# A change to a kernel

A Trainium2 kernel in Tile for eight cores. Each change is traced through the code before it is run; then its result is given, and at the end why.

## The inputs

From the reference program:

~~~python
kernel_name = 'mk_macaron_d1_jaxref_r2_cab18e'
~~~

The reference program's inputs, by name, type and shape, before any split over the cores:

~~~text
L0_attn_inp: bfloat16 [4, 2048, 512]
L0_attn_W_in: bfloat16 [512, 2048]
L0_attn_conv_w: bfloat16 [4, 1, 1024]
L0_attn_conv_b: bfloat16 [1024]
L0_attn_W_x: bfloat16 [1024, 32]
L0_attn_W_dt: bfloat16 [1024, 1024]
L0_attn_b_dt: bfloat16 [1024]
L0_attn_W_out: bfloat16 [1024, 512]
L0_attn_A: bfloat16 [1024, 16]
L0_attn_D: bfloat16 [1024]
L0_ffn_W_r: bfloat16 [512, 512]
L0_ffn_W_k: bfloat16 [512, 512]
L0_ffn_W_v: bfloat16 [512, 512]
L0_ffn_mu_r: bfloat16 [512]
L0_ffn_mu_k: bfloat16 [512]
~~~

## The kernel

This version passes the check below.

~~~python
import numpy as np
import concourse.bass as bass
import concourse.tile as tile
from concourse import mybir
from concourse.libnrt import PhysicalAddress, get_dma_mask_from_physical, logical_to_physical_core_id
from concourse.kernels.custom_comms.operand import DstId, remote_transfer
F32 = mybir.dt.float32
BF16 = mybir.dt.bfloat16
ACT = mybir.ActivationFunctionType
ALU = mybir.AluOpType
DR = bass.MemoryType.DRAM
PS = bass.MemoryType.PSUM
T = 2048
FCH = [(0, 512), (512, 512), (1024, 512), (1536, 256), (1792, 256)]
MCH = [(0, 384), (384, 512), (896, 512), (1408, 384), (1792, 256)]
NF, NM = len(FCH), len(MCH)
def y_pieces(c):
    s, n = MCH[c]
    out = []
    for f, (fs, fn) in enumerate(FCH):
        h = fn // 2
        for r in range(2):
            a, b = max(s, fs + r * h), min(s + n, fs + r * h + h)
            if a < b:
                out.append((f, r, a - s, a - fs - r * h, b - a))
    return out
NS = 16
def input_shard_spec():
    return {
        "L0_attn_inp": (("core_a", "core_b"), None, None),
        "L0_attn_conv_w": (None, None, "hbm"),
        "L0_attn_conv_b": ("hbm",),
        "L0_attn_W_dt": (None, "hbm"),
        "L0_attn_b_dt": ("hbm",),
        "L0_attn_A": ("hbm", None),
        "L0_attn_D": ("hbm",),
    }
def kernel(tc, ins, outs):
    K(tc, ins, outs).run()
class K:
    def __init__(self, tc, ins, outs):
        self.tc, self.nc, self.ins, self.out = tc, tc.nc, ins, outs[0]
    def run(self):
        tc, nc = self.tc, self.nc
        from contextlib import ExitStack
        with ExitStack() as st:
            pool = lambda name, bufs, **k: st.enter_context(tc.tile_pool(name=name, bufs=bufs, **k))
            self.cst = pool("cst", 1)
            self.w = pool("work", 2)
            self.dram = pool("dram", 1, space=DR)
            self.pm = {"A": pool("pmA", 2, space=PS), "B": pool("pmB", 2, space=PS)}
            self.pb = pool("pb", 3, space=PS)
            self.py = pool("py", 1, space=PS)
            self.pid = nc.sync.partition_id()
            self.r = self.pid % 2
            d = self.dram
            self.xh_d = [d.tile([128, 4, FCH[f][1]], BF16, name=f"xh{f}") for f in range(NF)]
            self.u_d = [d.tile([2, 128, 4 * n], BF16, name=f"ud{c}") for c, (s, n) in enumerate(MCH)]
            self.y_d = [d.tile([2, 128, 4, n // 2], BF16, name=f"yd{f}") for f, (s, n) in enumerate(FCH)]
            self.h_d = [d.tile([128, 4], BF16, name=f"hd{c}") for c in range(NF)]
            self.o_d = [d.tile([8, 128, (n // 256) * 512], BF16, name=f"od{c}") for c, (s, n) in enumerate(FCH)]
            self.res_d = [d.tile([n // 2, 512], F32, name=f"res{f}") for f, (s, n) in enumerate(FCH)]
            self.ct_d = [d.tile([NS, n], BF16, name=f"ctd{c}") for c, (s, n) in enumerate(MCH)]
            shared = [t[:] for t in self.xh_d + self.u_d + self.y_d + self.h_d + self.o_d]
            nsem = NF + NM + NM + NF + NF
            with tc.collective(replica_groups=[list(range(8))], shared_outs=shared, sems=nsem) as cc:
                self.cc = cc
                sems = list(cc.sems)
                take = lambda k: [sems.pop(0) for _ in range(k)]
                self.s_x, self.s_u, self.s_y, self.s_h, self.s_o = take(NF), take(NM), take(NM), take(NF), take(NF)
                with tc.manual_schedule(engines={mybir.EngineType.Activation, mybir.EngineType.PE, mybir.EngineType.DVE, mybir.EngineType.Pool, mybir.EngineType.SP}):
                    self.body()
    LA, LB, LY = 5, 2, 7
    RATE = 1900
    def body(self):
        self.st, self.fin_x, self.fin_y = {}, set(), set()
        self.events, self.now, self.acc = [], 0, 0.0
        self.cols = self.credit = 0
        c = self.consts_f()
        next(c)
        self.q = {"A": [c, self.consts_m()], "B": [self.F1(0, "B")]}
        self.wait = {"A": 0, "B": 0}
        while self.q["B"]:
            self.credit = 1 << 20
            self.tick()
        while self.q["A"]:
            self.credit = 1 << 20
            self.tick()
        self.halo_send0()
        self.q = {"A": [self.M(0, "A")], "B": [self.F1(1, "B")]}
        while self.q["A"]:
            self.tick()
        self.q["A"] = [self.M(c, "A") for c in range(1, NM)] + [self.F2(NF - 2, "A")]
        self.q["B"] += [self.F1(f, "B") for f in range(2, NF)] + [self.F2(f, "B") for f in range(NF - 2)]
        self.q["C"], self.wait["C"] = [self.F2(NF - 1, "C")], 0
        items = [(c, ct, si) for c in range(NM) for ct in range(4) for si in range(NS)]
        for it in items[:self.LA]:
            self.exp(it)
        for it in items[:self.LB]:
            self.bv(it)
        for k, it in enumerate(items):
            if k + self.LA < len(items):
                self.exp(items[k + self.LA])
            if k + self.LB < len(items):
                self.bv(items[k + self.LB])
            self.item(it)
            self.acc += (MCH[it[0]][1] + 50) / 562
            while self.acc >= 1:
                self.acc -= 1
                self.tick()
        while any(self.q.values()) or self.events:
            self.credit = 1 << 20
            self.tick()
    def at(self, lag, fn):
        self.events.append((self.now + lag, fn))
    def tick(self):
        self.now += 1
        due = [e for e in self.events if e[0] <= self.now]
        self.events = [e for e in self.events if e[0] > self.now]
        for _, fn in due:
            fn()
        self.credit = min(self.credit + self.RATE, max(self.credit, 2 * self.RATE))
        go = self.credit > 0
        self.cols = 0
        for k in self.q:
            self.wait[k] -= 1
            q = self.q[k]
            if self.wait[k] > 0 or not go:
                continue
            while q:
                try:
                    self.wait[k] = next(q[0]) or 1
                    break
                except StopIteration:
                    q.pop(0)
        self.credit -= self.cols
    def mul(self, out, lhsT, rhs, n, **k):
        self.nc.tensor.matmul(out, lhsT, rhs, **k)
        self.cols += n
    def need(self, c):
        n = 0
        while c not in self.st:
            n += 1
            self.tick()
        if n:
            print("chunk", c, "late by", n)
    def pair_send(self, sem, make):
        tc, cc = self.tc, self.cc
        for arm in tc.SwitchCoreId([mybir.EngineType.Pool], n=128):
            me = arm.pa.phys
            rank = arm.logical % 2
            tr = []
            for dst_rank in range(2):
                sds = make(rank, dst_rank)
                pa = PhysicalAddress.from_phys((me & ~1) | ((me & 1) ^ rank ^ dst_rank))
                for i, sd in enumerate(sds):
                    e = 8 // len(sds)
                    tr.append(remote_transfer(
                        dst_ids=[DstId(rid=pa.rid, pnc=pa.pnc)],
                        dma_engine_mask=((1 << e) - 1) << (8 * dst_rank + e * i),
                        remote_sem=(sem[dst_rank] if isinstance(sem, tuple) else sem).sem,
                        src=sd[0], dst=sd[1]))
            if tr:
                cc.remote_dma_fused(tr)
    def consts_f(self):
        nc, c, ins, w = self.nc, self.cst, self.ins, self.w
        r = self.r
        self.x0 = self.f1_load(0)
        wn = {}
        for nm in ("r", "k", "v"):
            wn[nm] = w.tile([128, 4, 512], BF16, tag="h4", name="wnat", bufs=4)
            nc.sync.dma_start(wn[nm][:], ins["L0_ffn_W_" + nm][:, :].rearrange("(a p) c -> p a c", p=128))
        idf = w.tile([128, 128], F32, tag="x1", name="idf", bufs=1)
        nc.scalar.dma_start(idf[:], nc.inline_tensor(np.eye(128, dtype=np.float32), name="ident_f")[:])
        def vec(name, k, dt=F32, eng=nc.sync):
            t = c.tile([128, k], BF16, name=name + "_b")
            eng.dma_start(t[:], ins[name][:].rearrange("(k p) -> p k", p=128))
            t2 = c.tile([128, k], F32, name=name + "_f")
            nc.vector.tensor_copy(t2[:], t[:])
            return t2
        self.vec = vec
        H = 8
        hx = w.tile([H, 512], BF16, tag="lno", name="hx", bufs=2)
        nc.vector.memset(hx[:], 0.0)
        self.mh = c.tile([128, 4], F32, name="mh")
        nc.vector.memset(self.mh[:], -0.5)
        inp = ins["L0_attn_inp"]
        for f, (fs, fn) in enumerate(FCH):
            h = fn // 2
            row = r * (h - 1) if f == 0 else r * h + (fs - 1)
            nc.sync.dma_start(hx[f:f + 1, :], inp[0, bass.ds(row, 1), :])
        self.idb = c.tile([128, 128], BF16, name="idb")
        nc.vector.tensor_copy(self.idb[:], idf[:])
        rm = c.tile([128, 1], F32, name="rmask")
        rtab = nc.inline_tensor(np.repeat(np.arange(8) % 2, 128).astype(np.float32).reshape(8, 128, 1), name="rtab")
        nc.sync.dma_start(rm[:], rtab[bass.ds(self.pid, 1), :, :].rearrange("a p f -> (a p) f"))
        self.rmask = rm
        mu = {"r": vec("L0_ffn_mu_r", 4, eng=nc.scalar), "k": vec("L0_ffn_mu_k", 4, eng=nc.scalar)}
        self.fw = {}
        def prep(nm):
            if nm == "v":
                wt = c.tile([128, 4, 512], BF16, name="wvT")
                self.fw[nm] = wt
            else:
                w1 = c.tile([128, 4, 512], BF16, name=f"w{nm}1")
                w2 = c.tile([128, 4, 512], BF16, name=f"w{nm}2")
                self.fw[nm] = (w1, w2)
                om = c.tile([128, 4], F32, name=f"om{nm}")
                nc.vector.tensor_scalar(om[:], mu[nm][:], -1.0, 1.0, ALU.mult, ALU.add)
            for k in range(4):
                ps = self.pm["A"].tile([128, 512], BF16, tag="mm", name="psT") if k % 2 else self.pb.tile([128, 512], BF16, tag="b", name="psT")
                for a in range(4):
                    nc.tensor.transpose(ps[:, a * 128:(a + 1) * 128], wn[nm][:, a, k * 128:(k + 1) * 128], self.idb[:])
                if nm == "v":
                    if k % 2:
                        nc.vector.tensor_scalar(wt[:, k, :], ps[:], 0.25, None, ALU.mult)
                    else:
                        nc.scalar.activation(wt[:, k, :], ps[:], ACT.Copy, scale=0.25)
                else:
                    nc.vector.tensor_scalar(w1[:, k, :], ps[:], mu[nm][:, k:k + 1], None, ALU.mult)
                    nc.scalar.activation(w2[:, k, :], ps[:], ACT.Identity, scale=om[:, k:k + 1])
        self.rs0 = self.ln_stats([self.x0[:, i, :] for i in range(FCH[0][1] // 256)])
        prep("r")
        hxn = self.ln_apply(hx[:], self.ln_stats([hx[:]], H), 0, H)
        ps = self.pm["A"].tile([128, 512], BF16, tag="mm", name="psT")
        for k in range(4):
            nc.tensor.transpose(ps[:, k * H:(k + 1) * H], hxn[0:H, k * 128:(k + 1) * 128], self.idb[0:H, 0:H])
        self.f1halo = c.tile([128, 4, H], BF16, name="f1halo")
        nc.vector.tensor_copy(self.f1halo[:].rearrange("p k f -> p (k f)"), ps[:, 0:4 * H])
        nc.vector.tensor_scalar(self.f1halo[:, :, 0], self.f1halo[:, :, 0], self.rmask[:], None, ALU.mult)
        yield 1
        yield 2
        prep("k")
        yield 2
        prep("v")
        yield 1
    def consts_m(self):
        nc, c, ins, r, vec = self.nc, self.cst, self.ins, self.r, self.vec
        def mat(t, src):
            nc.sync.dma_start(t[:], src)
            return t
        Win = ins["L0_attn_W_in"]
        self.wx_in = mat(c.tile([128, 4, 512], BF16, name="winx"), Win[:, bass.ds(r * 512, 512)].rearrange("(k p) m -> p k m", p=128))
        self.wz_in = mat(c.tile([128, 4, 512], BF16, name="winz"), Win[:, bass.ds(r * 512 + 1024, 512)].rearrange("(k p) m -> p k m", p=128))
        self.wdt = mat(c.tile([128, 8, 512], BF16, name="wdt"), ins["L0_attn_W_dt"][:, :].rearrange("(k p) m -> p k m", p=128))
        self.wxp = mat(c.tile([128, 8, 32], BF16, name="wxp"), ins["L0_attn_W_x"][:, :].rearrange("(k p) m -> p k m", p=128))
        self.wout = mat(c.tile([128, 8, 512], BF16, name="wout"), ins["L0_attn_W_out"][:, :].rearrange("(k p) m -> p k m", p=128))
        yield 1
        ab = mat(c.tile([128, 4, NS], BF16, name="Ab"), ins["L0_attn_A"][:, :].rearrange("(k p) s -> p k s", p=128))
        yield 1
        self.A = c.tile([128, 4, NS], F32, name="Af")
        nc.vector.tensor_copy(self.A[:], ab[:])
        self.bdt = vec("L0_attn_b_dt", 4)
        self.cb = vec("L0_attn_conv_b", 4)
        Df = vec("L0_attn_D", 4)
        cwb = c.tile([128, 4, 4], BF16, name="cwb")
        for j in range(4):
            nc.sync.dma_start(cwb[:, j, :], ins["L0_attn_conv_w"][j, 0, :].rearrange("(k p) -> p k", p=128))
        cw = c.tile([128, 4, 4], F32, name="cw")
        nc.vector.tensor_copy(cw[:], cwb[:])
        self.cdiag = c.tile([128, 4, 4, 128], BF16, name="cdiag")
        self.ddiag = c.tile([128, 4, 128], BF16, name="ddiag")
        for ct in range(4):
            for j in range(4):
                nc.vector.tensor_scalar(self.cdiag[:, ct, j, :], self.idb[:], cw[:, j, ct:ct + 1], None, ALU.mult)
            yield 1
            nc.vector.tensor_scalar(self.ddiag[:, ct, :], self.idb[:], Df[:, ct:ct + 1], None, ALU.mult)
        yield 1
        self.carry = c.tile([128, 4, NS], F32, name="carry")
        nc.vector.memset(self.carry[:], 0.0)
        self.xhalo = c.tile([128, 4, 4], BF16, name="xhalo")
        self.zero4 = c.tile([128, 4], BF16, name="zero4")
        nc.vector.memset(self.zero4[:], 0.0)
    def ln_stats(self, xs, p=128):
        nc, w = self.nc, self.w
        k = len(xs)
        mv = w.tile([128, 2, 2], F32, tag="mv", name="mv")
        for i, x in enumerate(xs):
            bs = w.tile([128, 6], F32, tag="bs", name="bs")
            nc.vector.bn_stats(bs[0:p, :], x)
            nc.vector.bn_aggr(mv[0:p, i, :], bs[0:p, :])
        nm = w.tile([128, 4], F32, tag="nm", name="nm")
        nc.vector.tensor_scalar(nm[0:p, 0:k], mv[0:p, 0:k, 1], 1e-5, None, ALU.add)
        nc.vector.tensor_scalar(nm[0:p, 2:2 + k], mv[0:p, 0:k, 0], -1.0, None, ALU.mult)
        rs = w.tile([128, 4], F32, tag="rs", name="rs", bufs=4)
        nc.gpsimd.tensor_tensor(rs[0:p, 0:k], nm[0:p, 0:k], self.mh[0:p, 0:k], ALU.pow)
        nc.gpsimd.tensor_tensor(rs[0:p, 2:2 + k], nm[0:p, 2:2 + k], rs[0:p, 0:k], ALU.mult)
        return rs
    def ln_apply(self, x, rs, i, p=128):
        o = self.w.tile([128, 512], BF16, tag="lno", name="lno", bufs=2)
        self.nc.scalar.activation(o[0:p, :], x, ACT.Identity, bias=rs[0:p, 2 + i:3 + i], scale=rs[0:p, i:i + 1])
        return o
    def mm(self, Q, dt=F32):
        if Q == "C":
            return self.pb.tile([128, 512], dt, tag="b", name="mmC")
        return self.pm[Q].tile([128, 512], dt, tag="mm", name="mm" + Q)
    def transpose_to(self, Q, dst3, src):
        nc = self.nc
        ps = self.mm(Q, BF16)
        for k in range(4):
            nc.tensor.transpose(ps[:, k * 128:(k + 1) * 128], src[:, k * 128:(k + 1) * 128], self.idb[:])
        self.cols += 512
        self.at(1, lambda: nc.scalar.activation(dst3, ps[:].rearrange("p (k t) -> p k t", k=4), ACT.Copy))
    def norm_T(self, Q, xs, dst, rs=None, post=None):
        if rs is None:
            rs = self.ln_stats(xs)
            yield 5
        os = [self.ln_apply(x, rs, i) for i, x in enumerate(xs)]
        yield 2
        for i, o in enumerate(os):
            self.transpose_to(Q, dst(i), o)
            if post:
                post(i, o)
            yield 1
        yield 1
    def ffn(self, Q, xT, h, fin, kab=dict(tag="ka", bufs=1), thb=dict(tag="th", bufs=2)):
        nc, w = self.nc, self.w
        nt = h // 128
        wr1, wr2 = self.fw["r"]
        ths = []
        def tanh(th, ps):
            self.at(1, lambda: nc.scalar.activation(th[:], ps[:], ACT.Tanh, scale=0.5))
        for i in range(nt):
            ps = self.mm(Q)
            for k in range(4):
                self.mul(ps[:], xT[:, k, 1 + 128 * i:129 + 128 * i], wr1[:, k, :], 512, start=(k == 0), stop=False)
                self.mul(ps[:], xT[:, k, 128 * i:128 + 128 * i], wr2[:, k, :], 512, start=False, stop=(k == 3))
                if k == 1:
                    yield 1
            th = w.tile([128, 512], BF16, name="th", **thb)
            tanh(th, ps)
            ths.append(th)
            yield 1
        ka = w.tile([128, 4, 256], BF16, name="ka", **kab)
        wk1, wk2 = self.fw["k"]
        def relu2(m, ps):
            kr = w.tile([128, 256], BF16, tag="kr", name="kr", bufs=1)
            nc.scalar.activation(kr[:, 0:h], ps[:, 0:h], ACT.Relu)
            nc.scalar.activation(ka[:, m, 0:h], kr[:, 0:h], ACT.Square)
        for m in range(4):
            ps = self.mm(Q)
            for k in range(4):
                self.mul(ps[:, 0:h], wk1[:, k, m * 128:(m + 1) * 128], xT[:, k, 1:1 + h], h, start=(k == 0), stop=False)
                self.mul(ps[:, 0:h], wk2[:, k, m * 128:(m + 1) * 128], xT[:, k, 0:h], h, start=False, stop=(k == 3))
            self.at(1, lambda m=m, ps=ps: relu2(m, ps))
            yield 1
        yield 1
        for i in range(nt):
            ps = self.mm(Q)
            for m in range(4):
                self.mul(ps[:], ka[:, m, 128 * i:128 * i + 128], self.fw["v"][:, m, :], 512, start=(m == 0), stop=(m == 3))
            self.at(2, lambda i=i, ps=ps: fin(i, ths[i], ps))
            yield 1
        yield 2
    def f1_load(self, f):
        fs, fn = FCH[f]
        h = fn // 2
        x = self.w.tile([128, 2, 512], BF16, tag="f1x", name="f1x", bufs=1)
        inp = self.ins["L0_attn_inp"]
        self.nc.sync.dma_start(x[:, 0:h // 128, :], inp[0, bass.ds(self.r * h + fs, h), :].rearrange("(i p) d -> p i d", p=128))
        return x
    def F1(self, f, Q):
        nc, w = self.nc, self.w
        h = FCH[f][1] // 2
        nt = h // 128
        if f == 0:
            x = self.x0
        else:
            x = self.f1_load(f)
            yield 4
        xT = w.tile([128, 4, 257], BF16, tag="xT", name="xT", bufs=1)
        nc.vector.tensor_copy(xT[:, :, 0], self.f1halo[:, :, f])
        yield from self.norm_T(Q, [x[:, i, :] for i in range(nt)], lambda i: xT[:, :, 1 + 128 * i:129 + 128 * i], rs=self.rs0 if f == 0 else None)
        x1s = [w.tile([128, 512], F32, tag="x3", name="x1", bufs=2) for i in range(nt)]
        def fin(i, th, ps):
            nc.vector.scalar_tensor_tensor(x1s[i][:], th[:], 1.0, ps[:], ALU.add, ALU.mult)
            nc.gpsimd.tensor_tensor(x1s[i][:], x1s[i][:], x[:, i, :], ALU.add)
        yield from self.ffn(Q, xT, h, fin)
        yield 4
        x2T = w.tile([128, 4, h], BF16, tag=f"x2T{h}", name="x2T", bufs=1)
        def post(i, o):
            nc.gpsimd.tensor_tensor(x1s[i][:], x1s[i][:], o[:], ALU.add)
            nc.sync.dma_start(self.res_d[f][128 * i:128 * i + 128, :], x1s[i][:])
        yield from self.norm_T(Q, [x[:] for x in x1s], lambda i: x2T[:, :, 128 * i:128 * i + 128], post=post)
        yield 1
        xh = self.xh_d[f]
        self.pair_send(self.s_x[f], lambda rank, dr: [(x2T[:], xh[:, :, rank * h:rank * h + h])])
        self.cc.wait_inc(self.s_x[f], 16, acquire=[xh[:]])
        self.fin_x.add(f)
        print("F1", f, "end", self.now)
        yield 1
    def load_xh(self, dst, lo, hi):
        for f, (fs, fn) in enumerate(FCH):
            a, b = max(lo, fs), min(hi, fs + fn)
            if a < b:
                self.nc.sync.dma_start(dst[:, :, a - lo:b - lo], self.xh_d[f][:, :, a - fs:b - fs])
    def M(self, c, Q):
        nc, w = self.nc, self.w
        s, n = MCH[c]
        nb = n // 128
        first, last = c == 0, c == NM - 1
        lo, hi = (0 if first else s + 2), min(T, s + n + 2)
        nn = hi - lo
        off = lo - s
        while not all(f in self.fin_x for f, (fs, fn) in enumerate(FCH) if fs < hi):
            yield 1
        print("M", c, "start", self.now)
        yield 3
        xm = w.tile([128, 4, 516], BF16, tag="ua", name="xm", bufs=1)
        self.load_xh(xm, s, hi)
        yield 4
        base = 1 if first else 3
        xss = []
        def evx(ct, xs, ps):
            nc.scalar.activation(xs[:, base:base + nn], ps[:, 0:nn], ACT.Copy)
        def halo(ct, xs):
            if not last:
                nc.vector.tensor_copy(self.xhalo[:, ct, 0:3], xs[:, n:n + 3])
        for ct in range(4):
            xs = w.tile([128, 516], BF16, tag="xs", name="xs", bufs=4)
            if first:
                nc.vector.memset(xs[:, 0:1], 0.0)
            else:
                nc.vector.tensor_copy(xs[:, 0:3], self.xhalo[:, ct, 0:3])
            if last:
                nc.vector.memset(xs[:, base + nn:base + nn + 2], 0.0)
            ps = self.mm(Q)
            for k in range(4):
                self.mul(ps[:, 0:nn], self.wx_in[:, k, ct * 128:(ct + 1) * 128], xm[:, k, off:off + nn], nn, start=(k == 0), stop=(k == 3))
            self.at(1, lambda ct=ct, xs=xs, ps=ps: evx(ct, xs, ps))
            self.at(4, lambda ct=ct, xs=xs: halo(ct, xs))
            xss.append(xs)
            yield 1
        while c >= 2 and c - 2 not in self.fin_y:
            yield 1
        z = w.tile([128, 4, 512], BF16, tag="z", name="z")
        u = w.tile([128, 4, 512], BF16, tag="u", name="u")
        early = c <= 1
        def silu(t):
            nc.scalar.activation(t[:, :, 0:n], t[:, :, 0:n], ACT.Silu)
        for ct in range(4):
            ps = self.mm(Q)
            for j in range(4):
                self.mul(ps[:, 0:n], self.cdiag[:, ct, j, :], xss[ct][:, j:j + n], n, start=(j == 0), stop=(j == 3))
            if first:
                nc.scalar.activation(u[:, ct, 0:n], ps[:, 0:n], ACT.Silu, bias=self.cb[:, ct:ct + 1])
            else:
                self.at(1, lambda ct=ct, ps=ps: nc.scalar.activation(u[:, ct, 0:n], ps[:, 0:n], ACT.Identity, bias=self.cb[:, ct:ct + 1]))
            yield 1
        ud = self.u_d[c]
        def usend():
            self.pair_send(self.s_u[c], lambda rank, dr: [(u[:, k, 0:n], ud[rank, :, k * n:(k + 1) * n]) for k in range(4)])
            self.cc.wait_inc(self.s_u[c], 16, acquire=[ud[:]])
        if early:
            if not first:
                silu(u)
            yield 1
            usend()
        for ct in range(4):
            ps = self.mm(Q)
            for k in range(4):
                self.mul(ps[:, 0:n], self.wz_in[:, k, ct * 128:(ct + 1) * 128], xm[:, k, 0:n], n, start=(k == 0), stop=(k == 3))
            if first:
                nc.scalar.activation(z[:, ct, 0:n], ps[:, 0:n], ACT.Silu)
            else:
                self.at(1, lambda ct=ct, ps=ps: nc.scalar.activation(z[:, ct, 0:n], ps[:, 0:n], ACT.Copy))
            yield 1
        if not early:
            yield 1
            silu(u)
            silu(z)
            yield 1
            usend()
            yield 4
        ua = w.tile([128, 8, 512], BF16, tag="ua", name="ua", bufs=1)
        for rr in range(2):
            nc.sync.dma_start(ua[:, rr * 4:rr * 4 + 4, 0:n], ud[rr].rearrange("p (k t) -> p k t", k=4))
        yield 4
        ps = self.mm(Q)
        for k in range(8):
            self.mul(ps[0:2 * NS, 0:n], self.wxp[:, k, :], ua[:, k, 0:n], n, start=(k == 0), stop=(k == 7))
            if k == 3:
                yield 1
        bc = w.tile([2 * NS, 512], BF16, tag="bc", name="bc", bufs=1)
        yield 1
        nc.scalar.activation(bc[:, 0:n], ps[0:2 * NS, 0:n], ACT.Copy)
        bt = w.tile([128, 4, NS], F32, tag="bt", name="bt")
        delta = w.tile([128, 4, 512], BF16, tag="delta", name="delta")
        dB = []
        def btr():
            nc.sync.dma_start(self.ct_d[c][:], bc[NS:2 * NS, 0:n])
            ps = self.mm(Q, BF16)
            for tb in range(nb):
                nc.tensor.transpose(ps[:, tb * NS:(tb + 1) * NS], bc[0:NS, tb * 128:(tb + 1) * 128], self.idb[0:NS, 0:NS])
            self.at(1, lambda: nc.scalar.activation(bt[:, 0:nb, :], ps[:, 0:nb * NS].rearrange("p (b s) -> p b s", s=NS), ACT.Copy))
            for tb in range(nb):
                self.at(3 + 4 * tb if c else 2 + tb, lambda tb=tb: diag(tb))
        def diag(tb):
            db = w.tile([128, NS, 128], BF16, tag="dB", name="dB", bufs=8)
            nc.gpsimd.affine_select(out=db[:], in_=bt[:, tb, :].unsqueeze(2).to_broadcast([128, NS, 128]), pattern=[[0, NS], [1, 128]],
                                    base=0, channel_multiplier=-1, compare_op=ALU.is_equal, fill=0.0)
            dB.append(db)
        for ct in range(4):
            ps = self.mm(Q)
            for k in range(8):
                self.mul(ps[:, 0:n], self.wdt[:, k, ct * 128:(ct + 1) * 128], ua[:, k, 0:n], n, start=(k == 0), stop=(k == 7))
                if k == 3:
                    yield 1
            self.at(1, lambda ct=ct, ps=ps: nc.scalar.activation(delta[:, ct, 0:n], ps[:, 0:n], ACT.Identity, bias=self.bdt[:, ct:ct + 1]))
            yield 1
            if ct == 0:
                btr()
                yield 1
        yield 1
        if early and not first:
            silu(z)
        nc.scalar.activation(delta[:, :, 0:n], delta[:, :, 0:n], ACT.Softplus)
        yield 3
        vT = []
        def tr(ct):
            ps = self.mm(Q, BF16)
            for tb in range(nb):
                nc.tensor.transpose(ps[:, tb * 128:(tb + 1) * 128], v[:, ct, tb * 128:(tb + 1) * 128], self.idb[:])
            vt = w.tile([128, 512], BF16, tag="vT", name="vT", bufs=6)
            self.at(1, lambda: nc.scalar.activation(vt[:, 0:n], ps[:, 0:n], ACT.Copy))
            vT.append(vt)
        v = w.tile([128, 4, 512], BF16, tag="ua", name="v", bufs=1)
        nc.vector.tensor_tensor(v[:, :, 0:n], delta[:, :, 0:n], u[:, :, 0:n], ALU.mult)
        yield 1
        for ct in range(4):
            tr(ct)
            yield 1
        yield 1
        while len(dB) < nb:
            yield 1
        Cb = []
        for g in range(4):
            cb = w.tile([128, 4, 512], BF16, tag="Cb", name="Cb", bufs=6)
            nc.sync.dma_start(cb[:, :, 0:n], self.ct_d[c][4 * g:4 * g + 4, :].unsqueeze(0).to_broadcast([128, 4, n]))
            Cb.append(cb)
        print("M", c, "end", self.now)
        self.st[c] = dict(u=u, z=z, delta=delta, vT=vT, dB=dB, Cb=Cb)
        yield 1
    def exp(self, it):
        c, ct, si = it
        self.need(c)
        n = MCH[c][1]
        S = self.st[c]
        a = self.w.tile([128, 512], F32, tag="a", name="a", bufs=5)
        self.nc.scalar.activation(a[:, 0:n], S["delta"][:, ct, 0:n], ACT.Exp, scale=self.A[:, ct, si:si + 1])
        S["a", ct, si] = a
    def bv(self, it):
        c, ct, si = it
        S = self.st[c]
        b = self.pb.tile([128, 512], F32, tag="b", name="b")
        for tb in range(MCH[c][1] // 128):
            self.nc.tensor.matmul(b[:, tb * 128:(tb + 1) * 128], S["vT"][ct][:, tb * 128:(tb + 1) * 128], S["dB"][tb][:, si, :], start=True, stop=True)
        S["b", ct, si] = b
    def item(self, it):
        c, ct, si = it
        nc, w = self.nc, self.w
        n = MCH[c][1]
        S = self.st[c]
        g, q = si // 4, si % 4
        if q == 0:
            S["h4"] = w.tile([128, 4, 512], BF16, tag="h4", name="h4", bufs=4)
        h4 = S["h4"]
        init = 0.0 if c == 0 else self.carry[:, ct, si:si + 1]
        nc.vector.tensor_tensor_scan(h4[:, q, 0:n], S.pop(("a", ct, si))[:, 0:n], S.pop(("b", ct, si))[:, 0:n], init, ALU.mult, ALU.add)
        if q < 3:
            return
        if c < NM - 1:
            nc.gpsimd.tensor_copy(self.carry[:, ct, 4 * g:4 * g + 4], h4[:, :, n - 1])
        nc.gpsimd.tensor_tensor(h4[:, :, 0:n], h4[:, :, 0:n], S["Cb"][g][:, :, 0:n], ALU.mult)
        self.at(self.LY, lambda: self.ysum(c, ct, g, h4))
    def ysum(self, c, ct, g, h4):
        nc = self.nc
        n = MCH[c][1]
        S = self.st[c]
        if g == 0:
            S["y"] = self.py.tile([128, 512], F32, tag="y", name="yps")
        y = S["y"]
        for q in range(4):
            nc.tensor.matmul(y[:, 0:n], self.idb[:], h4[:, q, 0:n], start=(g == 0 and q == 0), stop=False)
        if g < 3:
            return
        nc.tensor.matmul(y[:, 0:n], self.ddiag[:, ct, :], S["u"][:, ct, 0:n], start=False, stop=True)
        self.at(2, lambda: self.gate(c, ct, y))
    def gate(self, c, ct, y):
        nc = self.nc
        n = MCH[c][1]
        z = self.st[c]["z"]
        nc.vector.tensor_tensor(z[:, ct, 0:n], y[:, 0:n], z[:, ct, 0:n], ALU.mult)
        if ct < 3:
            return
        self.at(2, lambda: self.ysend(c, z))
    def ysend(self, c, z):
        pcs = y_pieces(c)
        def mk(rank, dr):
            return [(z[:, k, a0:a0 + ln], self.y_d[f][rank, :, k, o:o + ln]) for (f, rk, a0, o, ln) in pcs if rk == dr for k in range(4)]
        self.pair_send(self.s_y[c], mk)
        self.cc.wait_inc(self.s_y[c], 16, acquire=[self.y_d[f][:] for f in sorted({p[0] for p in pcs})])
        self.fin_y.add(c)
        print("y", c, "sent", self.now)
        del self.st[c]
    def gather(self, sem, od, src):
        tc, cc = self.tc, self.cc
        for arm in tc.SwitchCoreId([mybir.EngineType.Pool], n=128):
            node = arm.pa.node_id
            base = arm.logical - arm.logical % 8
            phys = lambda r: logical_to_physical_core_id(base + r, node)
            mask = lambda r: 0x00FF if r == 0 else get_dma_mask_from_physical(phys(r), phys(0))
            rank = arm.logical % 8
            pa = PhysicalAddress.from_phys(phys(0), node_id=node)
            cc.remote_dma_fused([remote_transfer(dst_ids=[DstId(rid=pa.rid, pnc=pa.pnc)], dma_engine_mask=mask(rank),
                                                 remote_sem=sem.sem, src=src, dst=od[rank])])
            if rank == 0:
                cc.wait_inc(sem, sum(mask(r).bit_count() for r in range(8)), acquire=[od[:]])
    def halo_send0(self):
        z4 = self.zero4
        def mk(rank, dr):
            return [(z4[:], self.h_d[0][:])] if rank == dr == 0 else []
        self.pair_send((self.s_h[0], None), mk)
    def F2(self, f, Q):
        nc, w = self.nc, self.w
        s, n = FCH[f]
        h = n // 2
        nt = h // 128
        while not all(c in self.fin_y for c in range(NM) if MCH[c][0] < s + n):
            yield 1
        print("F2", f, "start", self.now)
        yield 5
        big = (lambda tag, bufs: dict(tag=tag, bufs=bufs)) if Q == "B" else (lambda tag, bufs: dict(tag="dB", bufs=8))
        ym = w.tile([128, 8, 256], BF16, name="ym", **big("ym", 1))
        for rr in range(2):
            nc.sync.dma_start(ym[:, rr * 4:rr * 4 + 4, 0:h], self.y_d[f][rr])
        x3s = [w.tile([128, 512], F32, name="x3", **big("x3", 2)) for i in range(nt)]
        for i in range(nt):
            nc.sync.dma_start(x3s[i][:], self.res_d[f][128 * i:128 * i + 128, :])
        yield 5
        xT = w.tile([128, 4, 257], BF16, name="xT", **big("xT", 1))
        for i in range(nt):
            ps = self.mm(Q)
            for k in range(8):
                self.mul(ps[:], ym[:, k, 128 * i:128 * i + 128], self.wout[:, k, :], 512, start=(k == 0), stop=(k == 7))
                if k == 3:
                    yield 1
            self.at(2, lambda i=i, ps=ps: nc.vector.tensor_tensor(x3s[i][:], x3s[i][:], ps[:], ALU.add))
            yield 1
        yield 2
        yield from self.norm_T(Q, [x[:] for x in x3s], lambda i: xT[:, :, 1 + 128 * i:129 + 128 * i])
        yield 2
        hl = w.tile([128, 4], BF16, tag="hl", name="hl")
        nc.vector.tensor_copy(hl[:], xT[:, :, h])
        def mk(rank, dr):
            if rank == dr or (rank == 1 and f == NF - 1):
                return []
            return [(hl[:], self.h_d[f if rank == 0 else f + 1][:])]
        self.pair_send((self.s_h[f + 1] if f + 1 < NF else None, self.s_h[f]), mk)
        self.cc.wait_inc(self.s_h[f], 8, acquire=[self.h_d[f][:]])
        yield 5
        hin = w.tile([128, 4], BF16, tag="hin", name="hin")
        nc.sync.dma_start(hin[:], self.h_d[f][:])
        yield 4
        nc.vector.tensor_copy(xT[:, :, 0], hin[:])
        yield 1
        ob = w.tile([128, 2, 512], BF16, name="ob", **big("ob", 1))
        def fin(i, th, ps):
            t = w.tile([128, 512], F32, tag="x1", name="x1", bufs=1)
            nc.vector.scalar_tensor_tensor(t[:], th[:], 1.0, ps[:], ALU.add, ALU.mult)
            nc.gpsimd.tensor_tensor(ob[:, i, :], t[:], x3s[i][:], ALU.add)
        yield from self.ffn(Q, xT, h, fin, dict(tag="ka", bufs=1) if Q == "B" else dict(tag="xs", bufs=4), dict(tag="th", bufs=2) if Q == "B" else dict(tag="xs", bufs=4))
        od = self.o_d[f]
        self.gather(self.s_o[f], od, ob[:, 0:nt, :].rearrange("p i d -> p (i d)"))
        def store():
          with self.tc.If(self.pid == 0):
            for b in range(4):
                for rr in range(2):
                    nc.sync.dma_start(self.out[b, s + rr * h:s + rr * h + h, :].rearrange("(i p) d -> p i d", p=128),
                                      od[2 * b + rr].rearrange("p (i d) -> p i d", d=512))
        print("F2", f, "end", self.now)
        self.at(25 if f < NF - 2 else 30, store)
        yield 1
~~~

## The check

Each version is built for the chip and then run in the instruction-level simulator with its race detector on. The run must end, and the outputs must be finite and agree with the reference within bounds. A version can fail by a data race, a semaphore race, a deadlock, NaN or inf, wrong values, a read of memory that it has not written, or a refusal by the build. The simulator fills memory that was never written with NaN and refuses most reads of bytes that still belong to an earlier tile. Tile gives a tile its slot at its first write; tiles of one tag take their slots in the order in which the code first writes them, while other ready work may be reordered; a deadlock over slots is found when the kernel is built.

## Change 1, to the kernel above

~~~diff
--- before.py
+++ after.py
@@ -58,7 +58,7 @@
             self.u_d = [d.tile([2, 128, 4 * n], BF16, name=f"ud{c}") for c, (s, n) in enumerate(MCH)]
             self.y_d = [d.tile([2, 128, 4, n // 2], BF16, name=f"yd{f}") for f, (s, n) in enumerate(FCH)]
             self.h_d = [d.tile([128, 4], BF16, name=f"hd{c}") for c in range(NF)]
-            self.o_d = [d.tile([8, 128, (n // 256) * 512], BF16, name=f"od{c}") for c, (s, n) in enumerate(FCH)]
+            self.o_d = [d.tile([8, n // 2, 512], BF16, name=f"od{c}") for c, (s, n) in enumerate(FCH)]
             self.res_d = [d.tile([n // 2, 512], F32, name=f"res{f}") for f, (s, n) in enumerate(FCH)]
             self.ct_d = [d.tile([NS, n], BF16, name=f"ctd{c}") for c, (s, n) in enumerate(MCH)]
             shared = [t[:] for t in self.xh_d + self.u_d + self.y_d + self.h_d + self.o_d]
@@ -70,22 +70,21 @@
                 self.s_x, self.s_u, self.s_y, self.s_h, self.s_o = take(NF), take(NM), take(NM), take(NF), take(NF)
                 with tc.manual_schedule(engines={mybir.EngineType.Activation, mybir.EngineType.PE, mybir.EngineType.DVE, mybir.EngineType.Pool, mybir.EngineType.SP}):
                     self.body()
-    LA, LB, LY = 5, 2, 7
-    RATE = 1900
+    LA, LB, LY = 5, 2, 9
+    RATE = 2048
     def body(self):
         self.st, self.fin_x, self.fin_y = {}, set(), set()
         self.events, self.now, self.acc = [], 0, 0.0
         self.cols = self.credit = 0
+        self.order = "CAB"
         c = self.consts_f()
         next(c)
         self.q = {"A": [c, self.consts_m()], "B": [self.F1(0, "B")]}
         self.wait = {"A": 0, "B": 0}
-        while self.q["B"]:
-            self.credit = 1 << 20
+        self.RATE = 8192
+        while self.q["B"] or self.q["A"]:
             self.tick()
-        while self.q["A"]:
-            self.credit = 1 << 20
-            self.tick()
+        self.RATE = 2048
         self.halo_send0()
         self.q = {"A": [self.M(0, "A")], "B": [self.F1(1, "B")]}
         while self.q["A"]:
@@ -93,6 +92,7 @@
         self.q["A"] = [self.M(c, "A") for c in range(1, NM)] + [self.F2(NF - 2, "A")]
         self.q["B"] += [self.F1(f, "B") for f in range(2, NF)] + [self.F2(f, "B") for f in range(NF - 2)]
         self.q["C"], self.wait["C"] = [self.F2(NF - 1, "C")], 0
+        self.RATE = 2048
         items = [(c, ct, si) for c in range(NM) for ct in range(4) for si in range(NS)]
         for it in items[:self.LA]:
             self.exp(it)
@@ -109,7 +109,7 @@
                 self.acc -= 1
                 self.tick()
         while any(self.q.values()) or self.events:
-            self.credit = 1 << 20
+            self.RATE = 3072
             self.tick()
     def at(self, lag, fn):
         self.events.append((self.now + lag, fn))
@@ -119,21 +119,25 @@
         self.events = [e for e in self.events if e[0] > self.now]
         for _, fn in due:
             fn()
-        self.credit = min(self.credit + self.RATE, max(self.credit, 2 * self.RATE))
-        go = self.credit > 0
-        self.cols = 0
+        self.credit = min(self.credit, 0) + self.RATE
         for k in self.q:
             self.wait[k] -= 1
-            q = self.q[k]
-            if self.wait[k] > 0 or not go:
-                continue
-            while q:
-                try:
-                    self.wait[k] = next(q[0]) or 1
-                    break
-                except StopIteration:
-                    q.pop(0)
-        self.credit -= self.cols
+        busy = True
+        while busy and self.credit > 0:
+            busy = False
+            for k in self.order:
+                q = self.q.get(k)
+                if not q or self.wait[k] > 0 or self.credit <= 0:
+                    continue
+                self.cols = 0
+                while q:
+                    try:
+                        self.wait[k] = next(q[0])
+                        break
+                    except StopIteration:
+                        q.pop(0)
+                self.credit -= self.cols
+                busy = True
     def mul(self, out, lhsT, rhs, n, **k):
         self.nc.tensor.matmul(out, lhsT, rhs, **k)
         self.cols += n
@@ -169,7 +173,8 @@
         wn = {}
         for nm in ("r", "k", "v"):
             wn[nm] = w.tile([128, 4, 512], BF16, tag="h4", name="wnat", bufs=4)
-            nc.sync.dma_start(wn[nm][:], ins["L0_ffn_W_" + nm][:, :].rearrange("(a p) c -> p a c", p=128))
+            if nm == "r":
+                nc.sync.dma_start(wn[nm][:], ins["L0_ffn_W_r"][:, :].rearrange("(a p) c -> p a c", p=128))
         idf = w.tile([128, 128], F32, tag="x1", name="idf", bufs=1)
         nc.scalar.dma_start(idf[:], nc.inline_tensor(np.eye(128, dtype=np.float32), name="ident_f")[:])
         def vec(name, k, dt=F32, eng=nc.sync):
@@ -189,6 +194,8 @@
             h = fn // 2
             row = r * (h - 1) if f == 0 else r * h + (fs - 1)
             nc.sync.dma_start(hx[f:f + 1, :], inp[0, bass.ds(row, 1), :])
+        for nm in ("k", "v"):
+            nc.sync.dma_start(wn[nm][:], ins["L0_ffn_W_" + nm][:, :].rearrange("(a p) c -> p a c", p=128))
         self.idb = c.tile([128, 128], BF16, name="idb")
         nc.vector.tensor_copy(self.idb[:], idf[:])
         rm = c.tile([128, 1], F32, name="rmask")
@@ -229,9 +236,9 @@
         nc.vector.tensor_copy(self.f1halo[:].rearrange("p k f -> p (k f)"), ps[:, 0:4 * H])
         nc.vector.tensor_scalar(self.f1halo[:, :, 0], self.f1halo[:, :, 0], self.rmask[:], None, ALU.mult)
         yield 1
-        yield 2
+        yield 5
         prep("k")
-        yield 2
+        yield 3
         prep("v")
         yield 1
     def consts_m(self):
@@ -325,8 +332,7 @@
             for k in range(4):
                 self.mul(ps[:], xT[:, k, 1 + 128 * i:129 + 128 * i], wr1[:, k, :], 512, start=(k == 0), stop=False)
                 self.mul(ps[:], xT[:, k, 128 * i:128 + 128 * i], wr2[:, k, :], 512, start=False, stop=(k == 3))
-                if k == 1:
-                    yield 1
+                yield 0
             th = w.tile([128, 512], BF16, name="th", **thb)
             tanh(th, ps)
             ths.append(th)
@@ -342,6 +348,8 @@
             for k in range(4):
                 self.mul(ps[:, 0:h], wk1[:, k, m * 128:(m + 1) * 128], xT[:, k, 1:1 + h], h, start=(k == 0), stop=False)
                 self.mul(ps[:, 0:h], wk2[:, k, m * 128:(m + 1) * 128], xT[:, k, 0:h], h, start=False, stop=(k == 3))
+                if k == 1:
+                    yield 0
             self.at(1, lambda m=m, ps=ps: relu2(m, ps))
             yield 1
         yield 1
@@ -349,6 +357,8 @@
             ps = self.mm(Q)
             for m in range(4):
                 self.mul(ps[:], ka[:, m, 128 * i:128 * i + 128], self.fw["v"][:, m, :], 512, start=(m == 0), stop=(m == 3))
+                if m == 1:
+                    yield 0
             self.at(2, lambda i=i, ps=ps: fin(i, ths[i], ps))
             yield 1
         yield 2
@@ -427,6 +437,8 @@
             ps = self.mm(Q)
             for k in range(4):
                 self.mul(ps[:, 0:nn], self.wx_in[:, k, ct * 128:(ct + 1) * 128], xm[:, k, off:off + nn], nn, start=(k == 0), stop=(k == 3))
+                if k == 1:
+                    yield 0
             self.at(1, lambda ct=ct, xs=xs, ps=ps: evx(ct, xs, ps))
             self.at(4, lambda ct=ct, xs=xs: halo(ct, xs))
             xss.append(xs)
@@ -442,6 +454,8 @@
             ps = self.mm(Q)
             for j in range(4):
                 self.mul(ps[:, 0:n], self.cdiag[:, ct, j, :], xss[ct][:, j:j + n], n, start=(j == 0), stop=(j == 3))
+                if j == 1:
+                    yield 0
             if first:
                 nc.scalar.activation(u[:, ct, 0:n], ps[:, 0:n], ACT.Silu, bias=self.cb[:, ct:ct + 1])
             else:
@@ -460,6 +474,8 @@
             ps = self.mm(Q)
             for k in range(4):
                 self.mul(ps[:, 0:n], self.wz_in[:, k, ct * 128:(ct + 1) * 128], xm[:, k, 0:n], n, start=(k == 0), stop=(k == 3))
+                if k == 1:
+                    yield 0
             if first:
                 nc.scalar.activation(z[:, ct, 0:n], ps[:, 0:n], ACT.Silu)
             else:
@@ -479,8 +495,8 @@
         ps = self.mm(Q)
         for k in range(8):
             self.mul(ps[0:2 * NS, 0:n], self.wxp[:, k, :], ua[:, k, 0:n], n, start=(k == 0), stop=(k == 7))
-            if k == 3:
-                yield 1
+            if k % 2 == 1:
+                yield 0
         bc = w.tile([2 * NS, 512], BF16, tag="bc", name="bc", bufs=1)
         yield 1
         nc.scalar.activation(bc[:, 0:n], ps[0:2 * NS, 0:n], ACT.Copy)
@@ -504,8 +520,8 @@
             ps = self.mm(Q)
             for k in range(8):
                 self.mul(ps[:, 0:n], self.wdt[:, k, ct * 128:(ct + 1) * 128], ua[:, k, 0:n], n, start=(k == 0), stop=(k == 7))
-                if k == 3:
-                    yield 1
+                if k % 2 == 1:
+                    yield 0
             self.at(1, lambda ct=ct, ps=ps: nc.scalar.activation(delta[:, ct, 0:n], ps[:, 0:n], ACT.Identity, bias=self.bdt[:, ct:ct + 1]))
             yield 1
             if ct == 0:
@@ -522,7 +538,10 @@
             for tb in range(nb):
                 nc.tensor.transpose(ps[:, tb * 128:(tb + 1) * 128], v[:, ct, tb * 128:(tb + 1) * 128], self.idb[:])
             vt = w.tile([128, 512], BF16, tag="vT", name="vT", bufs=6)
-            self.at(1, lambda: nc.scalar.activation(vt[:, 0:n], ps[:, 0:n], ACT.Copy))
+            if first:
+                nc.vector.tensor_copy(vt[:, 0:n], ps[:, 0:n])
+            else:
+                self.at(1, lambda: nc.scalar.activation(vt[:, 0:n], ps[:, 0:n], ACT.Copy))
             vT.append(vt)
         v = w.tile([128, 4, 512], BF16, tag="ua", name="v", bufs=1)
         nc.vector.tensor_tensor(v[:, :, 0:n], delta[:, :, 0:n], u[:, :, 0:n], ALU.mult)
@@ -546,7 +565,7 @@
         self.need(c)
         n = MCH[c][1]
         S = self.st[c]
-        a = self.w.tile([128, 512], F32, tag="a", name="a", bufs=5)
+        a = self.w.tile([128, 512], F32, tag="a", name="a", bufs=7)
         self.nc.scalar.activation(a[:, 0:n], S["delta"][:, ct, 0:n], ACT.Exp, scale=self.A[:, ct, si:si + 1])
         S["a", ct, si] = a
     def bv(self, it):
@@ -572,17 +591,17 @@
         if c < NM - 1:
             nc.gpsimd.tensor_copy(self.carry[:, ct, 4 * g:4 * g + 4], h4[:, :, n - 1])
         nc.gpsimd.tensor_tensor(h4[:, :, 0:n], h4[:, :, 0:n], S["Cb"][g][:, :, 0:n], ALU.mult)
-        self.at(self.LY, lambda: self.ysum(c, ct, g, h4))
-    def ysum(self, c, ct, g, h4):
+        for q in range(4):
+            self.at(self.LY - 2 + q // 2, lambda q=q: self.ysum(c, ct, g, q, h4))
+    def ysum(self, c, ct, g, q, h4):
         nc = self.nc
         n = MCH[c][1]
         S = self.st[c]
-        if g == 0:
+        if g == 0 and q == 0:
             S["y"] = self.py.tile([128, 512], F32, tag="y", name="yps")
         y = S["y"]
-        for q in range(4):
-            nc.tensor.matmul(y[:, 0:n], self.idb[:], h4[:, q, 0:n], start=(g == 0 and q == 0), stop=False)
-        if g < 3:
+        nc.tensor.matmul(y[:, 0:n], self.idb[:], h4[:, q, 0:n], start=(g == 0 and q == 0), stop=False)
+        if g < 3 or q < 3:
             return
         nc.tensor.matmul(y[:, 0:n], self.ddiag[:, ct, :], S["u"][:, ct, 0:n], start=False, stop=True)
         self.at(2, lambda: self.gate(c, ct, y))
@@ -613,7 +632,7 @@
             rank = arm.logical % 8
             pa = PhysicalAddress.from_phys(phys(0), node_id=node)
             cc.remote_dma_fused([remote_transfer(dst_ids=[DstId(rid=pa.rid, pnc=pa.pnc)], dma_engine_mask=mask(rank),
-                                                 remote_sem=sem.sem, src=src, dst=od[rank])])
+                                                 remote_sem=sem.sem, src=src, dst=od[rank].rearrange("(i p) d -> p i d", p=128))])
             if rank == 0:
                 cc.wait_inc(sem, sum(mask(r).bit_count() for r in range(8)), acquire=[od[:]])
     def halo_send0(self):
@@ -643,8 +662,8 @@
             ps = self.mm(Q)
             for k in range(8):
                 self.mul(ps[:], ym[:, k, 128 * i:128 * i + 128], self.wout[:, k, :], 512, start=(k == 0), stop=(k == 7))
-                if k == 3:
-                    yield 1
+                if k % 2 == 1:
+                    yield 0
             self.at(2, lambda i=i, ps=ps: nc.vector.tensor_tensor(x3s[i][:], x3s[i][:], ps[:], ALU.add))
             yield 1
         yield 2
@@ -669,15 +688,12 @@
             t = w.tile([128, 512], F32, tag="x1", name="x1", bufs=1)
             nc.vector.scalar_tensor_tensor(t[:], th[:], 1.0, ps[:], ALU.add, ALU.mult)
             nc.gpsimd.tensor_tensor(ob[:, i, :], t[:], x3s[i][:], ALU.add)
-        yield from self.ffn(Q, xT, h, fin, dict(tag="ka", bufs=1) if Q == "B" else dict(tag="xs", bufs=4), dict(tag="th", bufs=2) if Q == "B" else dict(tag="xs", bufs=4))
+        yield from self.ffn(Q, xT, h, fin, dict(tag="ka", bufs=1) if Q == "B" else dict(tag="delta" if Q == "A" else "u", bufs=2), dict(tag="th", bufs=2) if Q == "B" else dict(tag="xs", bufs=4))
         od = self.o_d[f]
-        self.gather(self.s_o[f], od, ob[:, 0:nt, :].rearrange("p i d -> p (i d)"))
+        self.gather(self.s_o[f], od, ob[:, 0:nt, :])
         def store():
           with self.tc.If(self.pid == 0):
-            for b in range(4):
-                for rr in range(2):
-                    nc.sync.dma_start(self.out[b, s + rr * h:s + rr * h + h, :].rearrange("(i p) d -> p i d", p=128),
-                                      od[2 * b + rr].rearrange("p (i d) -> p i d", d=512))
+            nc.sync.dma_start(self.out[:, s:s + n, :], od[:].rearrange("(b r) t d -> b (r t) d", r=2))
         print("F2", f, "end", self.now)
         self.at(25 if f < NF - 2 else 30, store)
         yield 1
~~~

### Trace

1. The hunks in order.
 - `o_d` becomes `[8, n // 2, 512]`. `LY` goes 7 to 9, and `RATE` becomes 2048, with 8192 in the prologue and 3072 at the tail.
 - `tick` becomes a credit loop over `"CAB"` in which `yield 0` continues inside the tick.
 - `consts_f`: the k and v weight loads move after the halo rows, and its waits become 5 and 3.
 - `ffn`, `M`, `F2`: middle yields become `yield 0`.
 - `tr` copies on DVE for chunk 0. Tag `a` goes from 5 to 7 buffers.
 - `ysum` is called per `q`, at lags 7, 7, 8, 8. This touches tag `h4` (4 slots), the `py` bank and PE order.
 - `gather`/`store` use the new `o_d` view. `ka` of F2 A moves to tag `delta`, and of F2 C to `u`.

2. The output layout. `od[rank].rearrange("(i p) d -> p i d", p=128)` is [128, nt, 512], equal to `ob[:, 0:nt, :]`. `od[:].rearrange("(b r) t d -> b (r t) d", r=2)` is [4, n, 512], and token rr*h+i*128+p lands where the old loop put it. The DMA stays DRAM to DRAM. It closes.

3. Does the new `tick` loop end? Each generator ends in a positive yield or StopIteration, and an empty queue is skipped by `if not q`. All yields carry integers. `self.q.get("C")` covers the prologue, where C is absent. It ends.

4. Are `fw["k"]` and `fw["v"]` filled before F1(0) reads them? A runs before B. Tick 1: A yields 5, B yields 2. Tick 6: A emits `prep("k")`, and B starts the r part. Tick 8: B reads `fw["k"]`. Tick 9: A emits `prep("v")`. Tick 13: B reads `fw["v"]`. Both are written first. The moved k and v loads still precede `prep("k")` and `prep("v")`, and keep r, k, v order in tag `h4`.

5. PSUM `mm` tags, 2 slots. Every group of matmuls ends in `yield 1`, and evacuation is emitted at most one tick later, or two for at most two tiles (F2 and the v part). At most two are live. For chunk 0, `nc.vector.tensor_copy(vt...)` reads bf16 PSUM into bf16 SBUF, which the Trainium skill's PSUM page permits for VectorE. It closes.

6. Space, in bytes per partition.
 - `cst`: weights 5×4096, winx and winz 8192, wdt 8192, wout 8192, cdiag 4096, ddiag 1024, the rest 2080: 52256.
 - `work`: h4 16384, x1 2048, lno 2048, statistics 320, ka/th/kr 4608, f1x 2048, xT 2080, x3 4096, x2T 3072, ua 8192, xs 4×1056=4224, z and u 16384, bc and bt 1536, delta 8192, dB 32768, vT 6144, Cb 24576, a 14336, ym/ob 6144, hl/hin 128: 159328.
 - The total is 211584 against about 208 KiB (224 KiB less the 16 KiB scratch, by the Trainium skill's SBUF page). The larger `a` (+4096) is met by `xs` no longer holding the 2048-byte `ka`. It fits.

7. `ka` in `delta` and `u`. F2(3) waits for `fin_y` 0..3, so the delta of chunk 3 is finished when ka becomes that tag's sixth tile; chunk 4 holds the other slot. F2(4) waits for all of `fin_y`, so u is free. No cycle.

8. `vT`, 6 slots. M(1) emits `tr(2)` about 37 ticks into chunk 0, by which time about 48 items have been emitted; the slot needs only ct 0 finished. M(2) waits for `fin_y` 0 (about tick 62) and reaches `tr(3)` near tick 90, at item 41 of chunk 1; ct 1 ended at item 31. The later chunks have similar room, and throttling only adds room.

9. `ysum` accumulation. A group's events are at +7, +7, +8, +8. The next group registers at least 2 ticks later even for n=256, so its first is at +9 or later. The matmuls reach the bank in order, with `start` only on g=0, q=0, and the stop last. Values are right.

10. Does the later `ysum` still come soon enough for tag `h4`? There are 4 slots, one per group. Group G's first scan, item K=4G, first-writes the slot of group G-4, which is released only after that group's q=3 matmul. That group registers at item i0=4(G-4)+3, so K=i0+13. For n=256 an item adds 306/562=0.5445 tick, and 13 items add 7.08 ticks. With the old lag 7, the matmuls are always emitted before item K. With the new lag 8 for q=2 and q=3 they need not be.

11. Real numbers for chunk 4. The accumulated ticks before it are 49.42+64+64+49.42=226.85, so the fraction is 0.847. Take local group 3: i0=15, 0.847+15×0.5445=9.01, so `now` is 9 (relative) and q=2, q=3 fire at 17. K=28 is the first item of group 7. After item 28 the sum is 0.847+29×0.5445=16.64, not yet 17. After item 29 it is 17.18, so the events fire only after item 29. Ticks added by `need` shift `now` but not this distance, since none occur inside chunk 4.

12. What stands on PE before those matmuls? Iteration 29 emits `self.bv(items[k + self.LB])`, which is bv(31), before its tick. `pb` has 3 slots, so b(31) takes the slot of b(28), with b(29) and b(30) live. That slot is released by scan 28. Scan 28 is the first writer of the h4 tile of group 7 and waits for group 3's q=2 and q=3 matmuls, which stand after bv(31) on PE. The ring is: scan(28) on the h4 slot, the slot on ysum(3), ysum(3) behind bv(31), bv(31) on scan(28).

13. Could some other order break the ring? PE and DVE are both in `tc.manual_schedule(engines=...)`, which takes these engines' order from the code, so bv(31) stays ahead. The larger `a` affects only the exps, not `b` or `h4`. An earlier instance exists: group 15 of chunk 3 has fraction 0.075 at item 63, and K=12 of chunk 4 lies 0.772+12×0.5445=7.31 ticks later. After K the sum is 7.93, after K+1 it is 8.47; bv(15) is then already emitted and needs scan(12). The same ring closes there first.

14. Why the old form is free of it: at lag 7 the same two cases reach 7.09 and 7.38 before item K, so all four matmuls stand ahead of bv(K+2) and the scan's slot is released.

15. Remaining place: `py`, 1 slot. For n=256 the next y matmul can be emitted at R+9 and the gate at R+10. At most two scans come between, and their bv are two items ahead, so over `pb` this adds no ring of its own.

16. Weighing. Layout, values, space and the moved reads close. The ring over `h4` and `pb` in the 256-column chunk follows from fixed emission order and does not depend on timing. It should be found as a slot deadlock when the kernel is built. The remaining doubt is whether the builder keeps PE in emitted order.

Verdict before the run: it deadlocks (chance of passing: 14 in 100).

### Result

The version deadlocked.

~~~text
concourse.bass_interp.DeadlockException: Deadlock detected!
Tile h4_6969 (needed by I-6970, InstTensorScalarPtr from kernel.py::588) is waiting for a slot of tag 'h4' (without tag= or offset=, a tile's tag is its name) of pool 'work' (bufs=4); all of that tag's slots are held by h4_6791, h4_6830, h4_6874, h4_6926.
Tile b_6973 (needed by I-6974, InstMatmult from kernel.py::576) is waiting for a slot of tag 'b' (without tag= or offset=, a tile's tag is its name) of pool 'pb' (bufs=3); all of that tag's slots are held by b_6948, b_6954, b_6966.
Tile a_6985 (needed by I-6986, InstActivation from kernel.py::569) is waiting for a slot of tag 'a' (without tag= or offset=, a tile's tag is its name) of pool 'work' (bufs=7); all of that tag's slots are held by a_6902, a_6921, a_6928, a_6946, a_6952, a_6964, a_6971.
If the tiles on a line above must be live at the same time, raise bufs= for their tag or give some of them another tag.
Core 0, ins I-6975, InstMatmult from kernel.py::576 deadlocked waiting for instruction I-6974, InstMatmult from kernel.py::576 to start in instruction I-6975
Core 0, ins I-6976, InstTensorScalarPtr from kernel.py::588 deadlocked waiting for instruction I-6970, InstTensorScalarPtr from kernel.py::588 to start in instruction I-6976
Core 0, ins I-6977, InstMatmult from kernel.py::603 deadlocked waiting for instruction I-6975, InstMatmult from kernel.py::576 to start in instruction I-6977
Core 0, ins I-6978, InstMatmult from kernel.py::603 deadlocked waiting for instruction I-6977, InstMatmult from kernel.py::603 to start in instruction I-6978
Core 0, ins I-6979, InstMatmult from kernel.py::606 deadlocked waiting for instruction I-6978, InstMatmult from kernel.py::603 to start in instruction I-6979
Core 0, ins I-6981, InstMatmult from kernel.py::142 deadlocked waiting for instruction I-6979, InstMatmult from kernel.py::606 to start in instruction I-6981
[cut]
~~~

## Trying a fix

Steps 10 to 13 found this ring: scan I-6970 needs `h4_6969`, the releasing matmuls I-6977 and I-6978 stand behind I-6974, and I-6974 needs `b_6973`. A repair must emit q=2 and q=3 by lag 7 around the 256-column chunk; space and PSUM leave no slot to add.

~~~diff
--- before.py
+++ after.py
@@ -593,5 +593,5 @@
         nc.gpsimd.tensor_tensor(h4[:, :, 0:n], h4[:, :, 0:n], S["Cb"][g][:, :, 0:n], ALU.mult)
         for q in range(4):
-            self.at(self.LY - 2 + q // 2, lambda q=q: self.ysum(c, ct, g, q, h4))
+            self.at(self.LY - 2 + q // 2 - (c >= NM - 2), lambda q=q: self.ysum(c, ct, g, q, h4))
     def ysum(self, c, ct, g, q, h4):
         nc = self.nc
~~~

Fourteen items, K included, add at least 7.62 ticks, so lag 7 puts the releasing matmuls ahead of bv(K+3). Chunks 0 to 2 keep an emission order that showed no ring. A new y group can start at R+8 with the gate at R+9; the at most two scans between already have their bv, and their h4 slots are free by then. F2(2) and F2(3) may move by one tick, and a fault in the unseen tail is the main risk. Chance of passing: 72 in 100.

The patched version passed the check.

The run confirms that lags 6, 6, 7, 7 in chunks 3 and 4 clear the ring and that the unseen tail passes; the patched version was not run on a chip. The patch cures the fault for the check. It gives up one tick of the longer `LY` there, though only the last group of chunk 3 needs it in that chunk. Setting `LY` to 8 for all chunks is another place; it is untested. For the ring over `h4` and `pb` the "must" before the run is too strict: with `LB` at 1, bv(K+3) is emitted after the ticks of item K+1, at least 8.17 ticks after the group registers, so lag 8 would come ahead of it; that is untested too.

## Why change 1 failed

On an engine kept in emission order, the last read that frees a slot has to be emitted before any instruction that waits, directly or through a scan, for that slot's next tile. The rule comes from the fixed order and the slots named in the message. Before the change, lag 7 lay within the at least 7.08 ticks of 13 small items, so all four matmuls came first; lag 8 does not.

On a chip. The build stops while the instructions are being ordered, so no program exists and nothing reaches a chip.

The trace in hindsight. The verdict before the run was right. Steps 10 to 13 decided it. Step 13's instance at the chunk 3 to chunk 4 border fits the message: it has two matmuls per bv, then two `ysum` matmuls and the `ddiag` one. The message names neither chunk nor item.

Step 6 is false in "The larger `a` (+4096) is met by `xs`": narrowing four `xs` slots from 2048 to 1056 frees 3968, 128 short. Its total still recounts to 211584.

The result settles step 16's doubt: the matmuls wait on PE in emitted order. The pass bears out step 15 for the patched version, where both the next y matmul and the gate come one tick earlier, at R+8 and R+9. Step 8 rests on estimated ticks.

To carry over. When a lag counted in ticks grows or work is split across it, convert it to loop items at the smallest chunk, and check that the matmul releasing a slot is emitted ahead of any matmul on the same engine that waits for the scan needing that slot.
